# Pipeline depth of the relative-score round trip through DRAM in the cross-attention section of the decoder layer

A Trainium2 kernel in raw Bass, reviewed for correctness before it was run.

## The reference

~~~python
import numpy as np
import jax
import jax.numpy as jnp
def _softmax(x, axis=-1):
    return jax.nn.softmax(x, axis=axis)
def _gelu(x):
    return jax.nn.gelu(x, approximate=True)
def _silu(x):
    return jax.nn.silu(x)
def _sigmoid(x):
    return jax.nn.sigmoid(x)
def _layernorm(x, axis=-1, eps=1e-05):
    m = jnp.mean(x, axis=axis, keepdims=True)
    v = jnp.var(x, axis=axis, keepdims=True)
    return (x - m) / jnp.sqrt(v + eps)
def _scatter_add(tgt, idx, src, axis=0):
    return tgt.at[idx].add(src)
def _segment_sum(src, seg, n):
    return jax.ops.segment_sum(src, seg, n)
kernel_name = 'mk_decoder_postln_d1_seqx_r2_d1cd95'
def setup_inputs(seed: int=0):
    np.random.seed(seed)
    _w = jnp.asarray
    def _rec_inputs():
        import jax
        import jax.numpy as jnp
        _rk = jax.random.key(seed)
        x = -0.0002928 + 1 * jax.random.normal(jax.random.fold_in(_rk, 1), (4, 1024, 512), jnp.float32)
        _lenS = 1024 - jax.random.randint(jax.random.fold_in(_rk, 7), (4,), 0, max(1, 1024 // 4) + 1, jnp.int32)
        _lenS2 = 1024 - jax.random.randint(jax.random.fold_in(_rk, 8), (4,), 0, max(1, 1024 // 4) + 1, jnp.int32)
        _ctx_1024P = jax.random.normal(jax.random.fold_in(_rk, 11), (4, 16, 512), jnp.float32)
        _ctx_1024c = jax.random.dirichlet(jax.random.fold_in(_rk, 511), 0.3 * jnp.ones((16,), jnp.float32), (4, 1024))
        _ctx_1024t = jnp.einsum('bsk,bkd->bsd', _ctx_1024c, _ctx_1024P)
        _ctx_1024t = _ctx_1024t * jax.lax.rsqrt(jnp.mean(jnp.square(_ctx_1024t)) + 1e-12) * 0.953939
        ctx_1024 = -1.39393e-06 + 0.999914 * (_ctx_1024t + 0.3 * jax.random.normal(jax.random.fold_in(_rk, 611), (4, 1024, 512), jnp.float32))
        return (x, ctx_1024)
    x, ctx_1024 = _rec_inputs()
    def _L0_attn_setup():
        import math
        import jax, jax.numpy as jnp
        import numpy as np
        NUM_BUCKETS = 32
        MAX_DISTANCE = 128
        N_HEADS = 16
        D_KV = 64
        def _relative_position_bucket(relative_position, num_buckets=NUM_BUCKETS, max_distance=MAX_DISTANCE):
            nb = num_buckets // 2
            n = -relative_position
            ret = (n < 0).astype(jnp.int32) * nb
            n = jnp.abs(n)
            max_exact = nb // 2
            is_small = n < max_exact
            val_if_large = max_exact + (jnp.log(jnp.maximum(n, 1).astype(jnp.float32) / max_exact) / math.log(max_distance / max_exact) * (nb - max_exact)).astype(jnp.int32)
            val_if_large = jnp.minimum(val_if_large, nb - 1)
            return ret + jnp.where(is_small, n, val_if_large)
        key = jax.random.key(seed)
        ks = jax.random.split(key, 6)
        d_model = 512
        inner = N_HEADS * D_KV
        scale = 1.0 / math.sqrt(d_model)
        x = jax.random.normal(ks[0], (2, 1024, d_model), dtype=jnp.float32)
        wq = jax.random.normal(ks[1], (d_model, inner), dtype=jnp.float32) * scale
        wk = jax.random.normal(ks[2], (d_model, inner), dtype=jnp.float32) * scale
        wv = jax.random.normal(ks[3], (d_model, inner), dtype=jnp.float32) * scale
        wo = jax.random.normal(ks[4], (inner, d_model), dtype=jnp.float32) * scale
        rel_emb = jax.random.normal(ks[5], (NUM_BUCKETS, N_HEADS), dtype=jnp.float32)
        return {'x': x, 'wq': wq, 'wk': wk, 'wv': wv, 'wo': wo, 'rel_emb': rel_emb}
    _L0_attn_all = _L0_attn_setup()
    _L0_attn_in = {k: v for k, v in _L0_attn_all.items() if k in ('wq', 'wk', 'wv', 'wo', 'rel_emb')}
    del _L0_attn_all
    def _L0_xattn_setup():
        import jax, jax.numpy as jnp
        import numpy as np
        import math
        D_MODEL = 512
        NUM_HEADS = 16
        MAX_LEN = 1024
        D_HEAD = D_MODEL // NUM_HEADS
        BATCH = 2
        SEQ = 1024
        def _skew(QEr):
            B, H, R, C = QEr.shape
            padded = jnp.pad(QEr, ((0, 0), (0, 0), (0, 0), (1, 0)))
            reshaped = padded.reshape(B, H, C + 1, R)
            return reshaped[:, :, 1:, :]
        root = jax.random.key(seed)
        ks = jax.random.split(root, 10)
        s = 1.0 / math.sqrt(D_MODEL)
        return {'query': jax.random.normal(ks[0], (BATCH, SEQ, D_MODEL), jnp.float32), 'key': jax.random.normal(ks[1], (BATCH, SEQ, D_MODEL), jnp.float32), 'value': jax.random.normal(ks[2], (BATCH, SEQ, D_MODEL), jnp.float32), 'Wq': jax.random.normal(ks[3], (D_MODEL, D_MODEL), jnp.float32) * s, 'bq': jax.random.normal(ks[4], (D_MODEL,), jnp.float32) * s, 'Wk': jax.random.normal(ks[5], (D_MODEL, D_MODEL), jnp.float32) * s, 'bk': jax.random.normal(ks[6], (D_MODEL,), jnp.float32) * s, 'Wv': jax.random.normal(ks[7], (D_MODEL, D_MODEL), jnp.float32) * s, 'bv': jax.random.normal(ks[8], (D_MODEL,), jnp.float32) * s, 'Er': jax.random.normal(ks[9], (MAX_LEN, D_HEAD), jnp.float32)}
    _L0_xattn_all = _L0_xattn_setup()
    _L0_xattn_in = {k: v for k, v in _L0_xattn_all.items() if k in ('Wq', 'bq', 'Wk', 'bk', 'Wv', 'bv', 'Er')}
    del _L0_xattn_all
    def _L0_ffn_setup():
        import jax, jax.numpy as jnp
        import numpy as np
        K = 128
        key = jax.random.key(seed)
        ks = jax.random.split(key, 9)
        B, S, D, O, E = (8, 1024, 512, 512, 16)
        def xavier(k_, shape):
            fan_in, fan_out = (shape[-2], shape[-1])
            lim = (6.0 / (fan_in + fan_out)) ** 0.5
            return jax.random.uniform(k_, shape, jnp.float32, -lim, lim)
        return {'x': jax.random.normal(ks[0], (B, S, D), jnp.float32), 'Wg': xavier(ks[1], (D, E)), 'bg': jnp.zeros((E,), jnp.float32), 'w1': xavier(ks[2], (E, D, O)), 'b1': xavier(ks[3], (E, 1)), 'w2': xavier(ks[4], (E, O, O)), 'b2': xavier(ks[5], (E, 1)), 'w3': xavier(ks[6], (E, O, O)), 'b3': xavier(ks[7], (E, 1))}
    _L0_ffn_all = _L0_ffn_setup()
    _L0_ffn_in = {k: v for k, v in _L0_ffn_all.items() if k in ('Wg', 'bg', 'w1', 'b1', 'w2', 'b2', 'w3', 'b3')}
    del _L0_ffn_all
    return {'x': x, 'ctx_1024': ctx_1024, 'L0_attn_wq': _L0_attn_in['wq'], 'L0_attn_wk': _L0_attn_in['wk'], 'L0_attn_wv': _L0_attn_in['wv'], 'L0_attn_wo': _L0_attn_in['wo'], 'L0_attn_rel_emb': _L0_attn_in['rel_emb'], 'L0_xattn_Wq': _L0_xattn_in['Wq'], 'L0_xattn_bq': _L0_xattn_in['bq'], 'L0_xattn_Wk': _L0_xattn_in['Wk'], 'L0_xattn_bk': _L0_xattn_in['bk'], 'L0_xattn_Wv': _L0_xattn_in['Wv'], 'L0_xattn_bv': _L0_xattn_in['bv'], 'L0_xattn_Er': _L0_xattn_in['Er'], 'L0_ffn_Wg': _L0_ffn_in['Wg'], 'L0_ffn_bg': _L0_ffn_in['bg'], 'L0_ffn_w1': _L0_ffn_in['w1'], 'L0_ffn_b1': _L0_ffn_in['b1'], 'L0_ffn_w2': _L0_ffn_in['w2'], 'L0_ffn_b2': _L0_ffn_in['b2'], 'L0_ffn_w3': _L0_ffn_in['w3'], 'L0_ffn_b3': _L0_ffn_in['b3']}
def reference(x, ctx_1024, L0_attn_wq, L0_attn_wk, L0_attn_wv, L0_attn_wo, L0_attn_rel_emb, L0_xattn_Wq, L0_xattn_bq, L0_xattn_Wk, L0_xattn_bk, L0_xattn_Wv, L0_xattn_bv, L0_xattn_Er, L0_ffn_Wg, L0_ffn_bg, L0_ffn_w1, L0_ffn_b1, L0_ffn_w2, L0_ffn_b2, L0_ffn_w3, L0_ffn_b3):
    import jax
    import jax.numpy as jnp
    def _L0_attn_ref(x, wq, wk, wv, wo, rel_emb):
        import math
        import jax, jax.numpy as jnp
        import numpy as np
        NUM_BUCKETS = 32
        MAX_DISTANCE = 128
        N_HEADS = 16
        D_KV = 64
        def _relative_position_bucket(relative_position, num_buckets=NUM_BUCKETS, max_distance=MAX_DISTANCE):
            nb = num_buckets // 2
            n = -relative_position
            ret = (n < 0).astype(jnp.int32) * nb
            n = jnp.abs(n)
            max_exact = nb // 2
            is_small = n < max_exact
            val_if_large = max_exact + (jnp.log(jnp.maximum(n, 1).astype(jnp.float32) / max_exact) / math.log(max_distance / max_exact) * (nb - max_exact)).astype(jnp.int32)
            val_if_large = jnp.minimum(val_if_large, nb - 1)
            return ret + jnp.where(is_small, n, val_if_large)
        B, S, D = x.shape
        q = (x @ wq).reshape(B, S, N_HEADS, D_KV)
        k = (x @ wk).reshape(B, S, N_HEADS, D_KV)
        v = (x @ wv).reshape(B, S, N_HEADS, D_KV)
        scores = jnp.einsum('bqhd,bkhd->bhqk', q, k)
        ctx = jnp.arange(S)[:, None]
        mem = jnp.arange(S)[None, :]
        buckets = _relative_position_bucket(mem - ctx)
        bias = rel_emb[buckets]
        bias = jnp.transpose(bias, (2, 0, 1))[None]
        scores = scores + bias
        weights = jax.nn.softmax(scores.astype(jnp.float32), axis=-1).astype(scores.dtype)
        context = jnp.einsum('bhqk,bkhd->bqhd', weights, v).reshape(B, S, N_HEADS * D_KV)
        return context @ wo
    def _L0_xattn_ref(query, key, value, Wq, bq, Wk, bk, Wv, bv, Er):
        import jax, jax.numpy as jnp
        import numpy as np
        import math
        D_MODEL = 512
        NUM_HEADS = 16
        MAX_LEN = 1024
        D_HEAD = D_MODEL // NUM_HEADS
        BATCH = 2
        SEQ = 1024
        def _skew(QEr):
            B, H, R, C = QEr.shape
            padded = jnp.pad(QEr, ((0, 0), (0, 0), (0, 0), (1, 0)))
            reshaped = padded.reshape(B, H, C + 1, R)
            return reshaped[:, :, 1:, :]
        B, S, D = query.shape
        H, dh = (NUM_HEADS, D_HEAD)
        q = (jnp.einsum('bsd,ed->bse', query, Wq) + bq).reshape(B, S, H, dh).transpose(0, 2, 1, 3)
        k = (jnp.einsum('bsd,ed->bse', key, Wk) + bk).reshape(B, S, H, dh).transpose(0, 2, 1, 3)
        v = (jnp.einsum('bsd,ed->bse', value, Wv) + bv).reshape(B, S, H, dh).transpose(0, 2, 1, 3)
        start = MAX_LEN - S
        Er_s = Er[start:, :]
        QEr = jnp.einsum('bhsd,ld->bhsl', q, Er_s)
        Srel = _skew(QEr)
        QK = jnp.einsum('bhsd,bhtd->bhst', q, k)
        attn = (QK + Srel) / math.sqrt(dh)
        causal = jnp.tril(jnp.ones((S, S), dtype=bool))
        attn = jnp.where(causal[None, None], attn, -jnp.inf)
        attn = jax.nn.softmax(attn, axis=-1)
        out = jnp.einsum('bhst,bhtd->bhsd', attn, v)
        out = out.transpose(0, 2, 1, 3).reshape(B, S, D)
        return out
    def _L0_ffn_ref(x, Wg, bg, w1, b1, w2, b2, w3, b3):
        import jax, jax.numpy as jnp
        import numpy as np
        K = 128
        B, S, D = x.shape
        E, _, O = w1.shape
        logits = jnp.einsum('bsd,de->bse', x, Wg) + bg
        probs = jax.nn.softmax(logits, axis=-2)
        pv = jnp.transpose(probs, (0, 2, 1))
        vals, idx = jax.lax.top_k(pv, K)
        bidx = jnp.arange(B)[:, None, None]
        tok = x[bidx, idx]
        b1b = b1[None, :, None, :]
        b2b = b2[None, :, None, :]
        b3b = b3[None, :, None, :]
        h = jax.nn.relu(jnp.einsum('bekd,edo->beko', tok, w1) + b1b)
        h = jax.nn.relu(jnp.einsum('bekd,edo->beko', h, w2) + b2b)
        h = jnp.einsum('bekd,edo->beko', h, w3) + b3b
        out = h * vals[..., None]
        outputs = jnp.zeros((B, S, O), x.dtype).at[bidx, idx].add(out)
        return outputs
    x = _layernorm(x + _L0_attn_ref(x, L0_attn_wq, L0_attn_wk, L0_attn_wv, L0_attn_wo, L0_attn_rel_emb), axis=-1)
    x = _layernorm(x + _L0_xattn_ref(x, ctx_1024, ctx_1024, L0_xattn_Wq, L0_xattn_bq, L0_xattn_Wk, L0_xattn_bk, L0_xattn_Wv, L0_xattn_bv, L0_xattn_Er), axis=-1)
    x = _layernorm(x + _L0_ffn_ref(x, L0_ffn_Wg, L0_ffn_bg, L0_ffn_w1, L0_ffn_b1, L0_ffn_w2, L0_ffn_b2, L0_ffn_w3, L0_ffn_b3), axis=-1)
    return x
_drawn_inputs = setup_inputs
def setup_inputs(seed=0):
    import zlib
    import numpy as np
    out = dict(_drawn_inputs(seed))
    spreads = {'L0_ffn_bg': (0.0, 2.0)}
    factors = {'L0_xattn_bq': 5.848,
     'L0_xattn_bk': 64.0,
     'L0_ffn_Wg': 8.0,
     'L0_ffn_w1': 8.0,
     'L0_ffn_b1': 8.0,
     'L0_ffn_w2': 8.0,
     'L0_ffn_b2': 39.327,
     'L0_ffn_w3': 8.0,
     'L0_ffn_b3': 64.0}
    for name, (base, spread) in spreads.items():
        noise = np.random.default_rng([zlib.crc32(name.encode()), seed]).standard_normal(out[name].shape)
        drawn = base * np.exp(spread * noise) if base else spread * noise
        out[name] = jnp.asarray(drawn.astype(out[name].dtype))
    for name, factor in factors.items():
        out[name] = (out[name] * factor).astype(out[name].dtype)
    return out
~~~

## The kernel before

This version passed the check below.

Parts that the change does not touch are left out, as marked.

~~~python
from contextlib import ExitStack
import numpy as np
import concourse.bass as bass
from concourse import mybir
F32 = mybir.dt.float32
F32R = mybir.dt.float32r
U32 = mybir.dt.uint32
ALU = mybir.AluOpType
ACT = mybir.ActivationFunctionType
AX = mybir.AxisListType
P = 128
S, D = 1024, 512
DC = D // P
ST = S // P
HALF = 512
HEADS = 16
DKV = 64
PAIRS = HEADS // 2
INNER = HEADS * DKV
IC = INNER // P
BUCKETS = 32
LINE = 2 * S
TOEP = 2 * S - P
DH = 32
QUADS = HEADS * DH // P
HPQ = P // DH
VW = DH + 2
TP = 2 * ST
QG = 2 * P
XT = HPQ * ST
LEAD = 7
XSCALE = float(DH) ** -0.5
E, TOPK = 16, 128
EPS = 1e-5
BIG = 3.0e38
EXTRA = 2
WXN = 3 * DC * P + EXTRA
def decoder_layer(nc, x, xT, cT, wqkv, wo, rel, onehot, wx, bv, erT, wg, bg, w1, b1, w2, b2, w3, b3,
                  row_base, ident_in, out):
    B = x.shape[0]
    ROWS = B * E
    with ExitStack() as ctx:
        def dram(name, shape):
            return nc.dram_tensor(name, shape, F32, kind="Internal").ap()
        lines_d = dram("lines_d", [HEADS, LINE])
        rows_d = dram("rows_d", [HEADS, P, LINE])
        skew_d = dram("skew_d", [XT, P * S])
        x2_d = dram("x2_d", [B * S, D])
        y_d = dram("y_d", [B * S, D])
        logit_d = dram("logit_d", [B, E, S])
        def sem(name):
            return ctx.enter_context(nc.semaphore(name))
        psum = ctx.enter_context(nc.psum_tensor("psum", [P, 8, HALF], F32))
        SLOT = [psum[:, 0:2, :].rearrange("p a n -> p (a n)"), psum[:, 2:4, :].rearrange("p a n -> p (a n)")]
        PT = [psum[:, 4, :], psum[:, 5, :]]
        OB = [psum[:, 6, :], psum[:, 7, :]]
        const_loaded = sem("const_loaded")
        line_made = sem("line_made")
        line_copied = sem("line_copied")
        line_stored = sem("line_stored")
        ones_set = sem("ones_set")
        xt_loaded = sem("xt_loaded")
        xr_loaded = sem("xr_loaded")
        wo_loaded = sem("wo_loaded")
        ct_loaded = sem("ct_loaded")
        w_loaded = sem("w_loaded")
        wx_loaded = sem("wx_loaded")
        table_loaded = [sem("table_a_loaded"), sem("table_b_loaded")]
        xt_free = sem("xt_free")
        w_free = sem("w_free")
        wx_free = sem("wx_free")
        wo_free = sem("wo_free")
        ct_free = sem("ct_free")
        table_free = [sem("table_a_free"), sem("table_b_free")]
        proj_for_act = sem("proj_for_act")
        proj_for_dve = sem("proj_for_dve")
        scores_ready = sem("scores_ready")
        rel_ready = sem("rel_ready")
        pt_for_act = sem("pt_for_act")
        pt_for_dve = sem("pt_for_dve")
        o_ready = sem("o_ready")
        y_ready = sem("y_ready")
        logits_ready = sem("logits_ready")
        hi_ready = sem("hi_ready")
        er_ready = sem("er_ready")
        q_split = sem("q_split")
        k_split = sem("k_split")
        q_stacked = [sem(f"q_stacked{i}") for i in range(HPQ)]
        k_stacked = [sem(f"k_stacked{i}") for i in range(HPQ)]
        slot_read = sem("slot_read")
        probs_scaled = sem("probs_scaled")
        evac_by_act = sem("evac_by_act")
        evac_by_dve = sem("evac_by_dve")
        y_added = sem("y_added")
        probs_ready = sem("probs_ready")
        pt_by_act = sem("pt_by_act")
        pt_by_dve = sem("pt_by_dve")
        o_free = sem("o_free")
        norm_ready = sem("norm_ready")
        logits_copied = sem("logits_copied")
        max_ready = sem("max_ready")
        sums_inverted = sem("sums_inverted")
        pt_hi_ready = sem("pt_hi_ready")
        o_low_copied = sem("o_low_copied")
        var_ready = sem("var_ready")
        root_ready = sem("root_ready")
        rel_copied = sem("rel_copied")
        rel_buf_free = sem("rel_buf_free")
        rel_stored = [sem(f"rel_stored{i}") for i in range(4)]
        skew_loaded = [sem(f"skew_loaded{i}") for i in range(4)]
        skew_free = sem("skew_free")
        masked = sem("masked")
        x2_ready = sem("x2_ready")
        x2_stored = sem("x2_stored")
        logits_out = sem("logits_out")
        dve_self = sem("dve_self")
        def sbp(name, shape, dt=F32):
            return ctx.enter_context(nc.sbuf_tensor(name, shape, dt))
        ident = sbp("ident", [P, P])
        wg_sb = sbp("wg_sb", [P, DC, E])
        bg_sb = sbp("bg_sb", [E, 1])
        bias1 = sbp("bias1", [P, E])
        bias2 = sbp("bias2", [P, E])
        bias3 = sbp("bias3", [P, E])
        base_sb = sbp("base_sb", [B * E, 1])
        stats = sbp("stats", [P, ST, 6])
        mv = sbp("mv", [P, ST, 2])
        veps = sbp("veps", [P, ST])
        root = sbp("root", [P, ST])
        inv = sbp("inv", [P, ST])
        rstd = sbp("rstd", [P, ST])
        attn = ExitStack()
        def sb(name, shape, dt=F32):
            return attn.enter_context(nc.sbuf_tensor(name, shape, dt))
        xt = sb("xt", [P, DC, S])
        xr = sb("xr", [P, ST, D])
        wct = sb("wct", [P, DC * S])
        wo_sb = wct[:, :].rearrange("p (c n) -> p c n", c=IC)
        ct = wct[:, :].rearrange("p (c n) -> p c n", c=DC)
        w_all = sb("w_all", [P, WXN])
        w_sb = w_all[:, 0:3 * DC * P].rearrange("p (a c n) -> p a c n", a=3, c=DC)
        wx_sb = w_all
        wxw = wx_sb[:, 0:3 * DC * P].rearrange("p (a c n) -> p a c n", a=3, c=DC)
        table = [sb("table_a", [P, TOEP]), sb("table_b", [P, TOEP])]
        stack = sb("stack", [P, 2 * HPQ, S], F32R)
        vt = sb("vt", [P, ST, 2, P], F32R)
        vx = sb("vx", [P, ST, HPQ, VW])
        sc = [sb(f"sc{i}", [P, S]) for i in range(4)]
        nmax = sb("nmax", [P, 4])
        ptx = [sc[3], sb("ptx", [P, S])]
        pts = sb("pts", [P, 4, ST, QG], F32R)
        pt_hi, pt_lo = ([pts[:, 2 * part + i, :, :] for i in range(2)] for part in range(2))
        o_low = sb("o_low", [P, 2, QG])
        psums = sb("psums", [P, 4])
        pinv = sb("pinv", [P, 4])
        big = sb("big", [P, IC, S])
        relb = [big[:, i, :] for i in range(4)]
        skw = [big[:, 4 + i, :] for i in range(4)]
        er_stack = sb("er_stack", [P, S], F32R)
        bv_sb = sb("bv_sb", [P, D])
        rx = sb("rx", [P, 2])
        lg = sc[1][0:E, :]
        er_raw = sc[1]
        q_hi, q_lo = (table[i][:, 0:S].bitcast(F32R) for i in range(2))
        k_hi, k_lo = (pts[:, i, 0:4, :].rearrange("p a n -> p (a n)") for i in range(2))
        HI, LO = (slice(0, DKV), slice(DKV, P)), (slice(DKV, P), slice(0, DKV))
        q_st = [stack[:, h, :] for h in range(2)]
        kh_st = [stack[:, 2 + h, :] for h in range(2)]
        kl_st = [stack[:, 4 + h, :] for h in range(2)]
        rel_sb = sc[0][0:BUCKETS, 0:HEADS]
        onehot_sb = big[0:BUCKETS, 0:2, :].rearrange("p a n -> p (a n)").rearrange("p (c n) -> p c n", c=4)
        line_sb = big[0:HEADS, 2:4, :].rearrange("p a n -> p (a n)").rearrange("p (c n) -> p c n", c=4)
        block = attn.enter_context(nc.Block())
        def width(t):
            return P * (t + 1)
        def wide_before(i):
            return (ST - 4) * (i // ST) + max(0, i % ST - 4)
        OX, REL = OB[0][:, 0:VW], OB[1]
        CONSTS = [(ident[:, :], ident_in), (wg_sb[:, :, :], wg.rearrange("(c p) e -> p c e", p=P)),
                  (bg_sb[:, :], bg.rearrange("(e a) -> e a", a=1)),
                  (bias1[:, :], b1.rearrange("e a -> a e").to_broadcast([P, E])),
                  (bias2[:, :], b2.rearrange("e a -> a e").to_broadcast([P, E])),
                  (bias3[:, :], b3.rearrange("e a -> a e").to_broadcast([P, E])),
                  (base_sb[:, :], row_base), (bv_sb[:, :], bv.rearrange("(a d) -> a d", a=1).to_broadcast([P, D])),
                  (rel_sb, rel), (onehot_sb, onehot.rearrange("b (c n) -> b c n", c=4))] + \
                 [(er_raw[DH * i:DH * i + DH, :], erT) for i in range(HPQ)]
        NCONST = 16 * len(CONSTS)
        @block.sync
        def _(sp):
            with nc.allow_non_contiguous_dma(reason="small constants"):
                for dst, src in CONSTS:
                    sp.dma_start(dst, src).then_inc(const_loaded, 16)
            sp.wait_ge(line_copied, 1)
            sp.dma_start(lines_d, line_sb.rearrange("h c n -> h (c n)")).then_inc(line_stored, 16)
            for free in (xt_free, w_free, wx_free, *table_free):
                sp.sem_inc(free, 1)
            sp.sem_inc(wo_free, QUADS)
            sp.sem_inc(skew_free, 4)
            with sp.Fori(0, B) as b:
                sp.wait_ge(xt_free, 1)
                sp.sem_inc(xt_free, -1)
                sp.dma_start(xt[:, :, :], xT[bass.ds(b, 1), :, :].rearrange("a p n -> (a p) n")
                             .rearrange("p (c n) -> p c n", c=DC)).then_inc(xt_loaded, 16)
                sp.dma_start(xr[:, :, :], x[bass.ds(b, 1), :, :].rearrange("a (t p) d -> p (a t) d", p=P)
                             ).then_inc(xr_loaded, 16)
                sp.wait_ge(wo_free, QUADS)
                sp.sem_inc(wo_free, -QUADS)
                sp.dma_start(wo_sb, wo.rearrange("(c p) n -> p c n", p=P)).then_inc(wo_loaded, 16)
                with sp.Fori(0, PAIRS) as hp:
                    sp.wait_ge(w_free, 1)
                    sp.sem_inc(w_free, -1)
                    sp.dma_start(w_all[:, 0:3 * DC * P],
                                 wqkv[bass.ds(hp, 1), :, :].rearrange("a p n -> (a p) n")
                                 ).then_inc(w_loaded, 16)
                    sp.wait_ge(line_stored, 16 * (HEADS + 1))
                    for i in range(2):
                        sp.wait_ge(table_free[i], 1)
                        sp.sem_inc(table_free[i], -1)
                        base = rows_d[bass.ds(2 * hp + i, 1), :, :].rearrange("a p n -> a (p n)")
                        skewed = base[:, P - 1:P - 1 + P * (LINE - 1)].rearrange("a (p n) -> (a p) n", n=LINE - 1)
                        sp.dma_start(table[i][:, :], skewed[:, 0:TOEP]).then_inc(table_loaded[i], 16)
                sp.wait_ge(ct_free, 1)
                sp.sem_inc(ct_free, -1)
                sp.dma_start(ct, cT[bass.ds(b, 1), :, :].rearrange("a p n -> (a p) n")
                             .rearrange("p (c n) -> p c n", c=DC)).then_inc(ct_loaded, 16)
                with sp.Fori(0, QUADS) as qd:
                    sp.wait_ge(wx_free, 1)
                    sp.sem_inc(wx_free, -1)
                    sp.dma_start(wx_sb[:, :], wx[bass.ds(qd, 1), :, :].rearrange("a p n -> (a p) n")
                                 ).then_inc(wx_loaded, 16)
                    def stack_part(parts, at, h, r, stacked):
                        sp.dma_start(stack[DH * r:DH * r + DH, at + h, :].bitcast(F32),
                                     parts[r][DH * h:DH * h + DH, :].bitcast(F32)).then_inc(stacked[h], 16)
                    k_parts = (k_hi, k_hi, k_lo, k_lo)
                    sp.wait_ge(q_split, 1)
                    sp.sem_inc(q_split, -1)
                    for h in range(HPQ):
                        for r in range(HPQ):
                            stack_part((q_hi, q_lo, q_hi, q_lo), 0, h, r, q_stacked)
                    sp.wait_ge(k_split, 1)
                    sp.sem_inc(k_split, -1)
                    for r in range(HPQ):
                        stack_part(k_parts, HPQ, 0, r, k_stacked)
                    LAG = 3
                    for i in range(XT + LAG):
                        if i < XT:
                            w = width(i % ST)
                            sp.wait_ge(rel_copied, i + 1)
                            sp.dma_start(skew_d[i, 0:P * w].rearrange("(p n) -> p n", n=w),
                                         relb[i % 4][:, 0:w]).then_inc(rel_stored[i % 4], 16)
                        h, r = i // ST + 1, i % ST - 3
                        if h < HPQ and 0 <= r < HPQ:
                            stack_part(k_parts, HPQ, h, r, k_stacked)
                        j = i - LAG
                        if j >= 0:
                            w = width(j % ST)
                            sp.wait_ge(rel_stored[j % 4], 16 * (j // 4 + 1))
                            sp.sem_inc(rel_buf_free, 1)
                            sp.wait_ge(skew_free, j + 1)
                            skewed = skew_d[j, P - 1:P - 1 + P * (w - 1)].rearrange("(p n) -> p n", n=w - 1)
                            src = bass.AP(tensor=skewed.tensor, offset=skewed.offset, ap=[[w - 1, P], [1, w]])
                            sp.dma_start(skw[j % 4][:, 0:w], src).then_inc(skew_loaded[j % 4], 16)
                    sp.sem_inc(rel_copied, -XT)
                    sp.sem_inc(skew_free, -XT)
                    for i in range(4):
                        sp.sem_inc(rel_stored[i], -16 * (XT // 4))
                sp.wait_ge(x2_ready, 1)
                sp.sem_inc(x2_ready, -1)
                for dst in (x2_d, y_d):
                    sp.dma_start(dst[bass.ds(b * S, S), :].rearrange("(t p) d -> p t d", p=P), xr[:, :, :]
                                 ).then_inc(x2_stored, 16)
                sp.wait_ge(logits_out, 1)
                sp.sem_inc(logits_out, -1)
                sp.dma_start(logit_d[bass.ds(b, 1), :, :].rearrange("a e n -> (a e) n"), lg
                             ).then_inc(x2_stored, 16)
                sp.wait_ge(x2_stored, 48)
                sp.sem_inc(x2_stored, -48)
        @block.gpsimd
        def _(pool):
            pool.memset(vx[:, :, :, DH:VW], 1.0).then_inc(ones_set, 1)
            with pool.Fori(0, B) as b:
                with pool.Fori(0, PAIRS):
                    for k in range(TP):
                        pool.wait_ge(sums_inverted, k + 1)
                        pool.tensor_scalar(sc[k % 4][:, :], sc[k % 4][:, :], pinv[:, k % 4:k % 4 + 1], 1.0,
                                           ALU.mult, ALU.mult).then_inc(probs_scaled, 1)
                    pool.sem_inc(sums_inverted, -TP)
                with pool.Fori(0, QUADS) as qd:
                    for i in range(XT):
                        t = i % ST
                        pool.wait_ge(skew_loaded[i % 4], 16 * (i // 4 + 1))
                        last = skw[i % 4][:, P * t:P * t + P]
                        pool.affine_select(out=last, in_=last, compare_op=ALU.is_ge, fill=-BIG, base=0,
                                           pattern=[[-1, P]], channel_multiplier=1).then_inc(masked, 1)
                    for i in range(4):
                        pool.sem_inc(skew_loaded[i], -16 * (XT // 4))
        @block.scalar
        def _(act):
            def exp_tile(k, buf, n, skewed=False, sums=None):
                act.wait_ge(max_ready, k + 1)
                if skewed:
                    act.sem_inc(skew_free, 1)
                act.activation(sc[buf][:, 0:n], sc[buf][:, 0:n], ACT.Exp, bias=nmax[:, buf:buf + 1],
                               scale=-1.0, accum_out=sums).then_inc(probs_ready, 1)
            def root_of_variance():
                act.wait_ge(var_ready, 1)
                act.sem_inc(var_ready, -1)
                act.activation(root[:, :], veps[:, :], ACT.Sqrt).then_inc(root_ready, 1)
            def even_transposes():
                for t in range(0, ST, 2):
                    act.wait_ge(pt_for_act, t // 2 + 1)
                    act.copy(xt[:, :, P * t:P * t + P], PT[0].rearrange("p (c n) -> p c n", c=DC)
                             ).then_inc(pt_by_act, 1)
                act.sem_inc(pt_for_act, -(ST // 2))
            act.wait_ge(line_made, 1)
            act.copy(line_sb, psum[0:HEADS, 0:4, :]).then_inc(line_copied, 1)
            act.wait_ge(line_stored, 16)
            for h in range(HEADS):
                act.dma_start(rows_d[h], lines_d[h:h + 1, :].to_broadcast([P, LINE])).then_inc(line_stored, 16)
            act.sem_inc(rel_buf_free, 4)
            act.wait_ge(const_loaded, NCONST)
            with act.Fori(0, B):
                with act.Fori(0, PAIRS):
                    act.wait_ge(proj_for_act, 1)
                    for h in range(2):
                        ins = act.copy(q_st[h][HI[h], :], SLOT[0][HI[h], :])
                    ins.then_inc(hi_ready, 1)
                    act.wait_ge(proj_for_act, 2)
                    for h in range(2):
                        for where in (HI[h], LO[h]):
                            ins = act.copy(kh_st[h][where, :], SLOT[1][HI[h], :])
                    ins.then_inc(hi_ready, 1)
                    for n in range(2):
                        act.wait_ge(proj_for_act, 3 + n)
                        for h in range(2):
                            ins = act.copy(vt[:, 4 * n:4 * n + 4, h, HI[h]],
                                           PT[n].rearrange("p (t h d) -> p t h d", t=4, h=2)[:, :, h, :])
                        ins.then_inc(hi_ready, 1)
                    act.sem_inc(proj_for_act, -4)
                    for k in range(TP + 5):
                        if k >= 6 and k % 2 == 0:
                            g = (k - 6) // 2
                            h = g // 4
                            act.wait_ge(o_ready, g + 1)
                            act.copy(o_low[HI[h], g % 2, :], OB[g % 2][LO[h], 0:QG]).then_inc(o_low_copied, 1)
                        if 3 <= k < TP + 3:
                            j = k - 3
                            q = P * (j % 2)
                            for half in range(2):
                                act.wait_ge(pt_for_act, 2 * j + half + 1)
                                act.copy(pt_hi[j // 2 % 2][:, 4 * half:4 * half + 4, q:q + P],
                                         PT[half].rearrange("p (c n) -> p c n", c=4)).then_inc(pt_hi_ready, 1)
                        if k < TP:
                            exp_tile(k, k % 4, S, sums=psums[:, k % 4:k % 4 + 1])
                            if k < 3:
                                act.sem_inc(slot_read, 1)
                            if k % ST == ST - 1:
                                act.sem_inc(table_free[k // ST], 1)
                    act.sem_inc(max_ready, -TP)
                    act.sem_inc(pt_for_act, -2 * TP)
                    act.sem_inc(o_ready, -TP // 2)
                root_of_variance()
                even_transposes()
                with act.Fori(0, QUADS):
                    for n, hi in enumerate((q_hi, k_hi)):
                        act.wait_ge(proj_for_act, n + 1)
                        act.activation(hi, SLOT[n], ACT.Identity, bias=wx_sb[:, WXN - 2 + n:WXN - 1 + n]
                                       ).then_inc(hi_ready, 1)
                    act.sem_inc(proj_for_act, -2)
                    def copy_rel(i, n):
                        m = min(HALF, width(i % ST) - n)
                        if i >= XT or m <= 0:
                            return
                        act.wait_ge(rel_ready, i + wide_before(i) + n // HALF + 1)
                        if n == 0:
                            act.wait_ge(rel_buf_free, i + 1)
                        act.copy(relb[i % 4][:, n:n + m], REL[:, 0:m]).then_inc(evac_by_act, 1)
                    for i in range(LEAD):
                        copy_rel(i, 0)
                        copy_rel(i, HALF)
                    for i in range(XT + 2):
                        copy_rel(i + LEAD, 0)
                        if 1 <= i < XT + 1:
                            exp_tile(i - 1, (i - 1) % 3, width((i - 1) % ST), skewed=True)
                        copy_rel(i + LEAD, HALF)
                        j = i - 2
                        if j >= 0 and j % ST >= 4:
                            w = width(j % ST)
                            act.wait_ge(pt_for_act, wide_before(j) + 1)
                            act.copy(ptx[j % 2][:, HALF:w], PT[1][:, 0:w - HALF]).then_inc(pt_by_act, 1)
                    act.sem_inc(max_ready, -XT)
                    act.sem_inc(pt_for_act, -wide_before(XT))
                    act.sem_inc(rel_ready, -(XT + wide_before(XT)))
                    act.sem_inc(rel_buf_free, -XT)
                root_of_variance()
                even_transposes()
        @block.vector
        def _(dve):
            def done(ins):
                ins.then_inc(dve_self, 1)
                dve.wait_ge(dve_self, 1)
                dve.sem_inc(dve_self, -1)
            def normalize_rows():
                for t in range(ST):
                    ins = dve.bn_aggr(mv[:, t, :], stats[:, t, :])
                done(ins)
                dve.tensor_scalar(veps[:, :], mv[:, :, 1], EPS, None, ALU.add).then_inc(var_ready, 1)
                dve.wait_ge(root_ready, 1)
                dve.sem_inc(root_ready, -1)
                done(dve.reciprocal(inv[:, :], root[:, :]))
                done(dve.tensor_tensor(inv[:, :], inv[:, :], veps[:, :], ALU.mult))
                done(dve.tensor_tensor(root[:, :], root[:, :], inv[:, :], ALU.add))
                done(dve.tensor_scalar(root[:, :], root[:, :], 0.5, None, ALU.mult))
                done(dve.reciprocal(rstd[:, :], root[:, :]))
                for t in range(ST):
                    dve.tensor_scalar(xr[:, t, :], xr[:, t, :], mv[:, t, 0:1], rstd[:, t:t + 1],
                                      ALU.subtract, ALU.mult).then_inc(norm_ready, 1)
            def odd_transposes():
                for t in range(1, ST, 2):
                    dve.wait_ge(pt_for_dve, t // 2 + 1)
                    dve.tensor_copy(xt[:, :, P * t:P * t + P], PT[1].rearrange("p (c n) -> p c n", c=DC)
                                    ).then_inc(pt_by_dve, 1)
                dve.sem_inc(pt_for_dve, -(ST // 2))
            dve.wait_ge(ones_set, 1)
            dve.wait_ge(const_loaded, NCONST)
            done(dve.tensor_copy(er_stack[:, :], er_raw[:, :]))
            dve.tensor_tensor(er_stack[DKV:P, :], er_raw[DKV:P, :], er_stack[DKV:P, :].bitcast(F32), ALU.subtract
                              ).then_inc(er_ready, 1)
            with dve.Fori(0, B):
                with dve.Fori(0, PAIRS) as hp:
                    dve.wait_ge(hi_ready, 1)
                    for h in range(2):
                        ins = dve.tensor_tensor(q_st[h][LO[h], :], SLOT[0][HI[h], :],
                                                q_st[h][HI[h], :].bitcast(F32), ALU.subtract)
                    ins.then_inc(evac_by_dve, 1)
                    dve.wait_ge(hi_ready, 2)
                    for h in range(2):
                        for where in (HI[h], LO[h]):
                            ins = dve.tensor_tensor(kl_st[h][where, :], SLOT[1][HI[h], :],
                                                    kh_st[h][HI[h], :].bitcast(F32), ALU.subtract)
                        ins.then_inc(evac_by_dve, 1)
                    for k in range(TP + 5):
                        if k < TP:
                            h, t = k // ST, k % ST
# ... lines 445 to 769 left out
        def sf(name, shape, dt=F32):
            return ffn.enter_context(nc.sbuf_tensor(name, shape, dt))
# ... lines 772 to 794 left out
        BANK = [psum[:, i, :] for i in range(8)]
# ... lines 796 to 885 left out
        def _(dve):
# ... lines 887 to 911 left out
            NT = B * P
# ... lines 913 to 954 left out
        def _(pe):
# ... lines 956 to 958 left out
            NT = B * P
# ... lines 960 to 993 left out
_BUCKETS, _FAR = 32, 128
# ... lines 995 to 1002 left out
def kernel(**inputs):
# ... lines 1004 to 1023 left out
    for name, v in arrays.items():
        v = np.ascontiguousarray(v)
        feeds[f"{name}_dram"] = v
        aps[name] = nc.dram_tensor(f"{name}_dram", v.shape, mybir.dt.from_np(v.dtype), kind="ExternalInput").ap()
    out = nc.dram_tensor("out_dram", (nb, S, D), F32, kind="ExternalOutput").ap()
# ... lines 1029 to 1032 left out
~~~

## The change

In cross-attention, each tile of relative scores is stored from `relb` to `skew_d` and loaded back skewed into `skw`. The sync engine issues the reload a fixed number of tiles after the store, so that the store's latency is covered by later stores. This version shortens that distance from three tiles to two, so each skewed tile arrives earlier and each `relb` buffer is handed back sooner. The four-deep buffers and all semaphore protocols stay the same.

~~~diff
--- before.py
+++ after.py
@@ -240,9 +240,9 @@
                     sp.wait_ge(k_split, 1)
                     sp.sem_inc(k_split, -1)
                     for r in range(HPQ):
                         stack_part(k_parts, HPQ, 0, r, k_stacked)
-                    LAG = 3
+                    LAG = 2
                     for i in range(XT + LAG):
                         if i < XT:
                             w = width(i % ST)
                             sp.wait_ge(rel_copied, i + 1)
~~~

## The check

The check is the build for the chip, then a run in the instruction-level simulator with its race detector on. The run must end, and the outputs must be finite and agree with the reference within bounds. The ways it can end:

A. it passes
B. a data race: two accesses to the same memory (SBUF, PSUM or DRAM) that nothing orders, a PSUM bank conflict among them
C. a semaphore race: a wait that different increments can meet, or an increment or clear that is not ordered with a wait and can change what the wait sees
D. deadlock or hang: instructions wait on each other for ever, whether the build finds the cycle, the simulator stops, or the run times out
E. NaN or inf turns up in an output or on the way
F. wrong values: finite, but they differ from the reference by more than the check allows
G. a read of memory that was never written or still holds another tile's data, or an access out of bounds
H. the build refuses the kernel: no space, an operand or instruction that the hardware rules do not allow, or a check of the builder such as low-precision accumulation
I. the chip stops the program with an error

## The review, before the run

Only the sync engine's loop over `XT + LAG` trips changes, with XT = 32. The store of tile i stays at trip i. The reload and the `rel_buf_free` release of tile j move from trip j+3 to trip j+2.

**Trip coverage.** `range(XT + LAG)` is now 34 trips, so j runs from 0 to 31 and every tile is released and loaded once. The closing decrements of 32 on `rel_copied` and `skew_free`, and of 128 on each `rel_stored`, still match the increments. `stack_part` is keyed on i < 32 only (the last is i = 22), so no slice is lost.

**DRAM store then load.** The load of j waits `rel_stored[j % 4]` at `16 * (j // 4 + 1)`. Stores i and i+4 share a semaphore. Store i is now waited for at trip i+2, before store i+4 is issued, so there is never a second store in flight on one semaphore. An early engine's count cannot meet the wait. The highest index read is 127 + 127(w-1) + w-1 = 128w-1, inside what the store wrote.

**`relb` reuse.** Act's copy i waits `rel_buf_free >= i + 1`. With the initial 4, that means releases 0..i-4. Each release follows the wait for its store, so the buffer has been read. Releasing earlier does not weaken this.

**`skw` reuse.** Load j waits `skew_free >= j + 1`. With the initial 4, that means `exp_tile` has passed `max_ready` for tile j-4. No ordering was borrowed from the longer lag. The same chain shows that the pool engine has consumed `skew_loaded[j % 4]` for j-4 before load j adds to it.

**Deadlock, the place that deserves the least trust.**
- Copy i on act needs release i-4. Release i-4 comes after load i-5, which needs `skew_free >= i - 4`, that is exponentials 0..i-9. Act performs copy i at its trip i-7, where the exponentials through i-9 are already done. This fits exactly, and LAG does not appear in it.
- Release j also needs `rel_copied >= j + LAG + 1`, which is now j+3 instead of j+4. That is a weaker demand.
- The one demand that gets stronger is on work issued at trip i, which follows the `skew_free` wait of trip i-1. That wait is now for i-2 rather than i-3.
- The stacking of K for head 1 ends at trip 6 and needs `skew_free >= 4`, which the initial credit meets.
- Head 2 ends at trip 14 and needs 12, that is exponential 7, while its scores start at tile 16.
- Head 3 ends at trip 22 and needs 20, that is exponential 15, while its scores start at tile 24.
- Neither wait depends on the head it feeds. With two score slots, the tensor engine cannot be at tile 16 before tile 14's slot has been read.

**Boundary between quads.** Act's `rel_buf_free` decrement follows exponential 31, which needs load 31, which follows release 31. All increments therefore precede it and 4 remain. `skew_free` may still gain four after sync's decrement, as before. The next quad's load 0 needs total exponentials through 28, which frees `skw[0]`.

**First use of `big` after self-attention.** Load 0 now follows `rel_copied >= 3` instead of 4. Any `rel_copied` of this quad already follows the new projections and `q_split`, so the old readers of `big` are finished.

**Omitted code.** The increments of `rel_copied` and `max_ready` are not shown. The arguments above need only that tile i's count comes after tile i's work, which the passing version required as well.

**Rest.** Shapes, dtypes, addresses, SBUF size and arithmetic are unchanged. The Trainium skill's DMA page asks for a full-count completion wait before a dependent DMA, and that wait is kept.

Chances: A 95%, B 1.5%, C 1%, D 1.5%, E 0.2%, F 0.4%, G 0.2%, H 0.1%, I 0.1%.

Forecast: A

## The result

The version passed the check.

## An earlier try

An earlier version of this change deadlocked:

~~~text
DeadlockException: Deadlock detected!
simulate(): machine quiescent with 8 timeline(s) still parked — deadlock:
  core 0 I-1432: parked on SemWait { wait: SyncWait { sync_type: semaphore, id: 122, ant_name: Some("scores_ready"), wait_mode: sem_ge_imm, wait_value: Some(3), wait_reg: None }, receive_overhead_ns: 11 }
  core 0 I-206: parked on SemWait { wait: SyncWait { sync_type: semaphore, id: 168, ant_name: Some("skew_free"), wait_mode: sem_ge_imm, wait_value: Some(5), wait_reg: None }, receive_overhead_ns: 0 }
  core 0 I-3156: parked on DeviceAcquire { device: Engine { engine: PE, component: WAIT_STAGE }, role: OTHER, parts: DeviceParts { mask: 65535, mode: 0 } }
  core 0 I-3156: parked on SemWait { wait: SyncWait { sync_type: semaphore, id: 146, ant_name: Some("probs_ready"), wait_mode: sem_ge_imm, wait_value: Some(1), wait_reg: None }, receive_overhead_ns: 29 }
  core 0 I-3158: parked on DeviceAcquire { device: Engine { engine: PE, component: WAIT_STAGE }, role: OTHER, parts: DeviceParts { mask: 65535, mode: 0 } }
[cut]
~~~

From that version to this one:

~~~diff
--- before.py
+++ after.py
@@ -22,19 +22,19 @@
 LINE = 2 * S
 TOEP = 2 * S - P
 DH = 32
 QUADS = HEADS * DH // P
 HPQ = P // DH
 VW = DH + 2
 TP = 2 * ST
 QG = 2 * P
 XT = HPQ * ST
-LEAD = 8
+LEAD = 7
 XSCALE = float(DH) ** -0.5
 E, TOPK = 16, 128
 EPS = 1e-5
 BIG = 3.0e38
 EXTRA = 2
 WXN = 3 * DC * P + EXTRA
 def decoder_layer(nc, x, xT, cT, wqkv, wo, rel, onehot, wx, bv, erT, wg, bg, w1, b1, w2, b2, w3, b3,
                   row_base, ident_in, out):
     B = x.shape[0]
@@ -235,19 +235,19 @@
                     sp.wait_ge(q_split, 1)
                     sp.sem_inc(q_split, -1)
                     for h in range(HPQ):
                         for r in range(HPQ):
                             stack_part((q_hi, q_lo, q_hi, q_lo), 0, h, r, q_stacked)
                     sp.wait_ge(k_split, 1)
                     sp.sem_inc(k_split, -1)
                     for r in range(HPQ):
                         stack_part(k_parts, HPQ, 0, r, k_stacked)
-                    LAG = 3
+                    LAG = 2
                     for i in range(XT + LAG):
                         if i < XT:
                             w = width(i % ST)
                             sp.wait_ge(rel_copied, i + 1)
                             sp.dma_start(skew_d[i, 0:P * w].rearrange("(p n) -> p n", n=w),
                                          relb[i % 4][:, 0:w]).then_inc(rel_stored[i % 4], 16)
                         h, r = i // ST + 1, i % ST - 3
                         if h < HPQ and 0 <= r < HPQ:
                             stack_part(k_parts, HPQ, h, r, k_stacked)
~~~

## Why

The change alters one number on the sync engine. Tile j's release of `relb` and its reload into `skw` move from trip j+3 to trip j+2. Three pairs of settings were run, with no other difference between them:

- LEAD 8, LAG 3 deadlocked.
- LEAD 7, LAG 3 passed.
- LEAD 7, LAG 2 passed.

**The ring between act and sync.** Act's `act.wait_ge(rel_buf_free, i + 1)`, with four credits given at the start, makes copy i need releases 0 to i-4. On sync, `sp.sem_inc(rel_buf_free, 1)` comes just before `sp.wait_ge(skew_free, j + 1)`. Release i-4 therefore lies behind load i-5. That load needs `skew_free` at i-4, and with four initial credits this means act must have passed the `max_ready` wait in `exp_tile` for tiles 0 to i-9. LAG cancels out, because release and load of one tile move together.

With LEAD at 7, copy i of the main loop stands in act's trip i-7. The call for tile i-9 stood in trip i-8, so it is already done.

**What a slip there does.** With LEAD at 8, act's trip 1 begins with the copy of tile 9, and the exponential of tile 0 comes after it in code order. Copy 9 needs release 5. On sync with LAG 3, trip 7 does release 4 and then waits for `skew_free` at 5 for load 4; release 5 is in trip 8, behind that wait. The fifth count comes only from the exponential of tile 0, so the two engines wait on each other.

The earlier try shows this: one timeline is parked on `skew_free` with `wait_value: Some(5)`, and another on `probs_ready` at 1, which agrees with no exponential of that quad having run. Act's own line is not among the printed ones. By the count, LEAD 8 with LAG 2 would stop in the same way (not run).

**The bound on LAG itself.** A trip stores before it releases. Store j+LAG waits `sp.wait_ge(rel_copied, i + 1)`, and copy j+4 needs release j. With LAG at 4, trip 4 would wait for copy 4, which needs release 0 later in that same trip: a deadlock by count (not run). By this count LAG 3 is the largest value that works, and LAG 2 moves away from the edge.

**Stores that share a semaphore.** Stores i and i+4 both count on `rel_stored[i % 4]`. Store i is now waited for in trip i+2, before store i+4 is issued, so the wait at `16 * (j // 4 + 1)` cannot be met by counts of a later store. That same wait orders the store of `skew_d[j]` before its reload, and act's next write to `relb[j % 4]` after the store has read it.

**The demand that grows.** Work in sync's trip i now follows a wait for `skew_free` at i-2 instead of i-3. Store i is among that work, but its release and its load lie behind load i-1 at either LAG, so it closes no new ring. The work left to check is `stack_part` for later heads. Head 2's last piece is in trip 14 and needs exponentials up to tile 7; its scores begin at tile 16. Head 3's is in trip 22 and needs up to tile 15, with scores from tile 24.

**Ends of the loop.** With `range(XT + LAG)`, j still runs from 0 to 31, so the closing decrements of 32 and 128 still match.

**Not settled.** The increments of `rel_copied` and `max_ready` are left out. The pass shows that they fit, but not their text. No timing is shown, so whether the shorter lag is faster stays open.

## On a chip

The order of store and reload rests on waits for the full count of 16 per DMA, which the Trainium skill's DMA page gives as the sign that all data has landed, and the code keeps one store in flight per `rel_stored` semaphore. How long real stores take, and whether a distance of two trips still hides them, is shown by nothing here. That would affect speed rather than values.

## The review in hindsight

The forecast was right. The deciding step was the count of the ring: copy i needs release i-4, which lies behind load i-5, which needs exponentials up to i-9, and "Act performs copy i at its trip i-7". The review called this "fits exactly, and LAG does not appear in it". The earlier try bears out the first half: one step more in LEAD, with LAG still at 3, deadlocked with a wait on `skew_free` at 5. The two passes at LEAD 7, with LAG 3 and LAG 2, agree with the second.

The review also found that work issued at trip i follows a stronger `skew_free` wait, and worked this out per head for the later `stack_part` transfers. It did not give the upper bound on LAG, namely that 4 would close a cycle inside one sync trip. That bound was not needed for a reduction.

## What to carry to other kernels

When a pipeline distance changes, write each buffer's reuse as a chain of indices through every engine and see whether the changed constant cancels. Here LAG cancelled in the ring through act and LEAD did not, and raising LEAD from 7 to 8 at LAG 3 was the difference between a pass and a deadlock. LAG still has its own bound from the order of store and release inside a trip, so check each ring separately. Count initial credits as part of the chain, and compare code order inside one trip: a wait placed before the step that feeds it is where the ring closes. A shorter lag may also delay other work queued on the same engine, so check that work's deadline too.
